# A change to a kernel

A Trainium2 kernel in raw Bass. Each change is traced through the code before it is run; then its result is given, and at the end why.

## The inputs

From the reference program:

~~~python
kernel_name = 'mk_vit_tower_postln_d2_tok_img256_r4_8ef08d'
~~~

The reference program's inputs, by name, type and shape:

~~~text
x: float32 [64, 1, 84, 84]
L0_tok_W: float32 [7, 64]
L0_tok_b: float32 [64]
L0_attn_Q: float32 [64, 64]
L0_attn_K: float32 [64, 64]
L0_attn_V: float32 [64, 64]
L0_ffn_Wr: float32 [64, 8]
L0_ffn_br: float32 [8]
L0_ffn_W1: float32 [8, 64, 64]
L0_ffn_b1: float32 [8, 64]
L0_ffn_g1: float32 [8, 64]
L0_ffn_be1: float32 [8, 64]
L0_ffn_m1: float32 [8, 64]
L0_ffn_v1: float32 [8, 64]
L0_ffn_W2: float32 [8, 64, 64]
L0_ffn_b2: float32 [8, 64]
L0_ffn_g2: float32 [8, 64]
L0_ffn_be2: float32 [8, 64]
L0_ffn_m2: float32 [8, 64]
L0_ffn_v2: float32 [8, 64]
L0_ffn_Wo: float32 [8, 64, 64]
L0_ffn_bo: float32 [8, 64]
L1_attn_E: float32 [64, 256]
L1_attn_Dx: float32 [256, 64]
L1_attn_Dy: float32 [256, 64]
L1_ffn_W_gat: float32 [64, 16]
L1_ffn_att_src: float32 [4, 4]
L1_ffn_att_dst: float32 [4, 4]
L1_ffn_b_gat: float32 [16]
L1_ffn_ln_gamma: float32 [16]
L1_ffn_ln_beta: float32 [16]
L1_ffn_W1: float32 [4, 64, 128]
L1_ffn_b1: float32 [4, 128]
L1_ffn_W2: float32 [4, 128, 64]
L1_ffn_b2: float32 [4, 64]
L1_ffn_edge_index: int32 [2, 262144]
~~~

## The kernel

This version passes the check below. Parts that the changes do not touch are left out, as marked.

~~~python
from contextlib import ExitStack
import numpy as np
import concourse.bass as bass
from concourse import mybir
ALU = mybir.AluOpType
ACT = mybir.ActivationFunctionType
F32 = mybir.dt.float32
BF16 = mybir.dt.bfloat16
I32 = mybir.dt.int32
AX_X = mybir.AxisListType.X
B, IMG = 64, 84
T, D = 64, 64
NTOK = B * T
P = 128
NC = NTOK // P
TILE = 512
NT = NTOK // TILE
# ... lines 18 to 22 left out
EXP1, HID1 = 4, 128
HEADS = 4
# ... lines 25 to 47 left out
KEY_BITS = 17
KEY_SET = 1 << KEY_BITS
KEY_LOW = 9
PART = 256
# ... lines 52 to 104 left out
class Steps:
    def __init__(self, eng, sem, base=0):
        self.eng, self.sem, self.base, self.n = eng, sem, base, 0
    def then(self, ins):
        self.mark(ins)
        self.wait()
    def wait(self):
        self.eng.wait_ge(self.sem, self.base + self.n)
# ... lines 113 to 116 left out
    def mark(self, ins):
        ins.then_inc(self.sem, 1)
        self.n += 1
        return self.n
# ... lines 121 to 125 left out
    st.sb = lambda name, shape, dt=F32: st.enter_context(nc.sbuf_tensor(name, shape, dt))
# ... lines 127 to 129 left out
    G.semaphores.append(nc.alloc_semaphore(name=name))
# ... lines 131 to 135 left out
    G.semaphores = []
LG = 4
LC = NC // LG
class LayerNorm:
# ... lines 140 to 177 left out
    def root(self, act, eps):
        act.wait_ge(self.sum_ready, 1)
        act.activation(self.std[:, :], self.sum[:, :], ACT.Sqrt, bias=eps, scale=1.0 / D).then_inc(self.std_ready, 1)
# ... lines 181 to 185 left out
    own.then(dve.scalar_tensor_tensor(out=x, in0=total.unsqueeze(len(shape) - 1).to_broadcast(shape), scalar=-1.0 / D,
                                      in1=x, op0=ALU.mult, op1=ALU.add))
# ... lines 188 to 191 left out
class ToFeatures:
# ... lines 193 to 207 left out
    def scalar(self, act, G):
        for g in range(0, NG, 2):
            act.wait_ge(self.turned, g + 1)
            act.copy(self.dst[:, g * TILE:(g + 1) * TILE], self.bank(G, g)[:, :]).then_inc(self.kept_act, 1)
    def vector(self, dve, G):
        for g in range(1, NG, 2):
            dve.wait_ge(self.turned, g + 1)
            dve.tensor_copy(self.dst[:, g * TILE:(g + 1) * TILE], self.bank(G, g)[:, :]).then_inc(self.kept_dve, 1)
# ... lines 216 to 220 left out
def tokens_and_counts(nc, G, A):
    with stage(nc, G) as st:
        X = st.sb("images", [IMG, B, IMG])
# ... lines 224 to 228 left out
        bias = st.sb("embed_b", [P, 1])
# ... lines 230 to 244 left out
        left = st.sb("left_keys", [P, 8])
# ... lines 246 to 265 left out
        with nc.Block() as block:
# ... lines 267 to 277 left out
            def _(act):
# ... lines 279 to 291 left out
                act.activation(G.keys[:, CAND:CAND + EW], srcf[:, :], ACT.Copy, bias=-1.0).then_inc(float_s, 1)
# ... lines 293 to 365 left out
            def _(dve):
# ... lines 367 to 381 left out
                dve.tensor_reduce(near_n[:, :], tmp[:, :], AX_X, ALU.add).then_inc(near_s, 1)
# ... lines 383 to 415 left out
                dve.max(left[:, :], near[:, :]).then_inc(left_s, 1)
# ... lines 417 to 453 left out
def attention0_and_sort(nc, G, A):
    with stage(nc, G) as st:
# ... lines 456 to 481 left out
        iota = G.iota[:, 0:P]
# ... lines 483 to 509 left out
        iota_s, c_in, none_s, none_in = st.sem("iota_s"), st.sem("later_in"), st.sem("empty_ready"), st.sem("emptied")
# ... lines 511 to 520 left out
        with nc.Block() as block:
            @block.gpsimd
            def _(pool):
                pool.iota(G.iota[:, :], [[1, SENT_RANKS]], base=0, channel_multiplier=0,
                          allow_small_or_imprecise_dtypes=True).then_inc(iota_s, 1)
# ... lines 526 to 554 left out
            def _(pe):
# ... lines 556 to 587 left out
                pe.wait_ge(hv_act, NT)
# ... lines 589 to 626 left out
                for k in range(4):
                    pe.wait_ge(t_act, NT)
# ... lines 629 to 635 left out
            def _(act):
                act.wait_ge(g_mm, 1)
                act.copy(GT[:, :], G.bank[0][:, 0:D]).then_inc(g_kept, 1)
                for g in range(NG):
                    act.wait_ge(z_mm, g + 1)
                    act.copy(Z[:, g * TILE:(g + 1) * TILE], G.bank[4 + g][:, :]).then_inc(z_act, 1)
# ... lines 642 to 658 left out
            def _(dve):
# ... lines 660 to 668 left out
                dve.wait_ge(iota_s, 1)
                m, n = batch_rounds(G, dve)
                wide = dve.value_load(G.wide[0:1, 0:1], min_val=0, max_val=1)
                def rounds_of(o, b, work):
# ... lines 673 to 676 left out
                    for js in ASKED:
# ... lines 678 to 683 left out
                        with dve.If(m - b * RB < j + 1):
                            dve.wait_ge(o.sem, o.base + at)
                            dve.sem_inc(o.sem, o.n - at)
                def sort_batch(o, b):
# ... lines 688 to 698 left out
                    for is_wide, keys in ((0, cand), (1, both)):
# ... lines 700 to 702 left out
                        with dve.If(wide < 1) if is_wide else dve.If(wide > 0):
                            dve.wait_ge(o.sem, o.base + at)
# ... lines 705 to 723 left out
                with dve.Fori(0, n) as b:
# ... lines 725 to 743 left out
                    for js in ASKED:
# ... lines 745 to 749 left out
                        with dve.If(m - b * RB < js[0] + 1):
                            dve.wait_ge(own, o.base + here)
# ... lines 752 to 769 left out
                    o.mark(dve.tensor_scalar(G.key_low[:, :], G.key_low[:, :], -float(1 << KEY_LOW - 1), None, ALU.add))
# ... lines 771 to 790 left out
                    with dve.If(n - b > 1):
                        sort_batch(o, b + 1)
                        dve.sem_inc(seen_dve, 1)
                    with dve.If(n - b < 2):
                        dve.wait_ge(own, o.base + at)
# ... lines 796 to 806 left out
                f.then(dve.tensor_scalar(tmax[:, :], tmx[:, :], float(PART), 1.0, ALU.min, ALU.max))
                f.mark(dve.tensor_scalar(over[:, 0:1], r_f[:, :], float(ALWAYS), None, ALU.is_gt))
                f.mark(dve.tensor_scalar(over[:, 1:2], tmx[:, :], float(SENT_RANKS), None, ALU.is_gt))
# ... lines 810 to 824 left out
                for k in range(4):
                    c = slice(8 * k, 8 * k + 8)
                    dve.wait_ge(o_mm, k + 1)
                    oa.then(dve.tensor_tensor(R[:, c, :], G.bank[k][:, :].rearrange("p (c d) -> p c d", d=D),
                                             rinv[:, c].unsqueeze(2).to_broadcast([P, 8, D]), ALU.mult))
# ... lines 830 to 832 left out
class Experts0Weights:
    def __init__(self, st):
        self.W1 = st.sb("e0_w1", [P, NPAIR, P])
# ... lines 836 to 843 left out
        self.par = {n: st.sb("e0_" + n, [P, NPAIR]) for n in ("b1", "g1", "be1", "m1", "v1", "A1", "B1", "t1")}
        self.par |= {n: st.sb("e0_" + n, [P, 2, NPAIR]) for n in ("b2", "g2", "be2", "m2", "v2", "A2", "B2", "t2", "low2")}
        self.scale = st.sb("e0_a2_diagonal", [P, NPAIR, P])
        self.bias = st.sb("e0_b2_by_expert", [P, NPAIR, EXP0])
# ... lines 848 to 851 left out
    def load(self, A, sp):
        w1 = A["L0_ffn_W1"].rearrange("e d h -> d e h")
        wo = A["L0_ffn_Wo"].rearrange("(q e) h d -> e h q d", e=2)
        for n in ("b1", "g1", "be1", "m1", "v1"):
# ... lines 856 to 860 left out
        for u in range(2):
            sp.dma_start(self.W1[rows_of(u), :, :].rearrange("d q (e h) -> d (q e) h", e=2), w1).then_inc(self.loaded, 16)
# ... lines 863 to 869 left out
    def roots(self, act):
        act.wait_ge(self.bn_in, 320)
        act.wait_ge(self.var_s, 1)
        act.activation(self.par["t1"][:, :], self.par["v1"][:, :], ACT.Sqrt, bias=self.eps[:, 0:1]).then_inc(self.std_s, 1)
        act.activation(self.par["t2"][:, :, :], self.par["v2"][:, :, :], ACT.Sqrt, bias=self.eps[:, 0:1]
                       ).then_inc(self.std_s, 1)
    def constants(self, dve):
# ... lines 877 to 879 left out
        o.mark(dve.memset(self.bias[:, :, :], 0.0))
# ... lines 881 to 883 left out
        centre(dve, o, self.bo[:, :].unsqueeze(1), self.bo_sum[:, :], [EXP0, 1, D])
    def fold(self, dve, ident):
# ... lines 886 to 896 left out
        for q in range(NPAIR):
            o.mark(dve.tensor_scalar(self.scale[:, q, :], ident[:, :], self.par["A2"][:, 0, q:q + 1], None, ALU.mult))
            for e in range(2):
                o.mark(dve.tensor_copy(self.bias[rows_of(e), q, 2 * q + e:2 * q + e + 1],
                                       self.par["B2"][rows_of(e), 0, q:q + 1]))
        o.wait()
def experts0(nc, G, A):
    w = G.e0
    with stage(nc, G) as st:
# ... lines 906 to 913 left out
        H1 = st.sb("e0_h1", [P, 2, 2, TILE])
        H2w = st.sb("e0_h2w", [P, 2, 2, NPAIR, TILE])
# ... lines 916 to 925 left out
        tf = ToFeatures(st, "ln1_turn", G.tm, G.hT, ln.normed)
        mean_sq = st.sb("mean_square_of_ln1", [P, NC])
        G.middle_written = st.sem("slots_written_1")
# ... lines 929 to 934 left out
        a2_rows, logits, bias = G.bank[5][:, 0:NPAIR * D], G.bank[4][:, 0:EXP0], G.bank[5][:, 256:256 + D]
        gates_t, bo_b2, gate_rows = G.bank[4][0:EXP0, P:2 * P], G.bank[6][0:EXP0, 0:D], G.bank[6][:, :]
        sent = G.bank[7][:, 0:2 * SENT_RANKS]
        with nc.Block() as block:
# ... lines 939 to 942 left out
            def _(pe):
                def layer1(n):
# ... lines 945 to 947 left out
                    for u in range(2):
                        r = rows_of(u)
                        pe.matmul(G.bank[2 * (n % 2) + u][:, :], w.W1[r, q, :], G.hT[r, g * TILE:(g + 1) * TILE],
# ... lines 951 to 986 left out
                for q in range(NPAIR):
                    pe.matmul(bo_b2, w.bias[:, q, :], w.Wo[:, 0, q, :], start=(q == 0), stop=False)
# ... lines 989 to 1005 left out
                pe.matmul(bias, gT[:, :], bo2[:, :], start=True, stop=True).then_inc(bias_mm, 1)
# ... lines 1007 to 1020 left out
            def _(act):
                def relu1(n):
                    for u in range(2):
# ... lines 1024 to 1027 left out
                        act.activation(H1[:, n % 2, u, :], G.bank[2 * (n % 2) + u][:, :], ACT.Relu,
                                       bias=w.par["B1"][:, q:q + 1], scale=w.par["A1"][:, q:q + 1]).then_inc(l1_s, 1)
                relu1(0)
                act.wait_ge(neg_s, 1)
                act.activation(gate[:, :], logits, ACT.Exp, bias=gm[:, 0:1], accum_out=gs[:, 0:1]).then_inc(exp_s, 1)
# ... lines 1033 to 1044 left out
            def _(dve):
                o = Steps(dve, own)
                def make(q):
                    if q >= SEND_BUFS:
                        dve.wait_ge(sent_s, q - SEND_BUFS + 1)
                    for i in range(SEND):
                        t = q * SEND + i
                        for k, key in enumerate((G.key_high, G.key_low)):
                            ins = dve.tensor_scalar(place[:, q % SEND_BUFS, i, k, :], G.iota[:, :], G.rank[:, t:t + 1],
                                                    key[:, t:t + 1], ALU.is_equal, ALU.mult)
                    ins.then_inc(made_s, 1)
                o.then(dve.tensor_reduce(feat[:, 0, :], G.hT[:, :].rearrange("d (b f) -> d f b", f=T), AX_X, ALU.add))
# ... lines 1057 to 1066 left out
                dve.tensor_reduce(gm[:, :], logits, AX_X, ALU.max, negate=True).then_inc(neg_s, 1)
# ... lines 1068 to 1075 left out
                dve.tensor_copy(bias_kept[:, :], bias).then_inc(kept_s, 1)
                dve.wait_ge(kept_s, 1)
                make(2)
                def gated(n, u):
                    g, q = n // NPAIR, n % NPAIR
                    dve.wait_ge(l2_mm, 2 * n + u + 1)
                    dve.scalar_tensor_tensor(
                        out=H2w[:, g % 2, u, q, :].rearrange("p (b f) -> p b f", f=T),
                        in0=G.bank[4 + u][:, :].rearrange("p (b f) -> p b f", f=T), scalar=w.par["low2"][:, u, q:q + 1],
                        in1=wrep[:, u, q, :].unsqueeze(1).to_broadcast([P, TILE // T, T]), op0=ALU.max, op1=ALU.mult
                        ).then_inc(gw_s, 1)
                for n in range(N):
# ... lines 1088 to 1093 left out
                    if g == 0:
                        c = slice(q * GC, (q + 1) * GC)
                        dve.tensor_tensor(G.tm[:, c, :], G.tm[:, c, :],
                                          bias_kept[:, :].unsqueeze(1).to_broadcast([P, GC, D]),
# ... lines 1098 to 1109 left out
                o.then(dve.scalar_tensor_tensor(out=G.raw[:, 0:SENT_RANKS], in0=sent[:, 0:SENT_RANKS],
                                                scalar=float(1 << KEY_LOW), in1=sent_low[:, :], op0=ALU.mult, op1=ALU.add))
                o.then(dve.tensor_scalar(G.raw[:, 0:SENT_RANKS], G.raw[:, 0:SENT_RANKS],
                                         float(KEY_SET - (1 << KEY_LOW - 1)), None, ALU.add))
# ... lines 1114 to 1117 left out
def load_list(G, A, eng, k, to, list_in):
    eng.dma_start(to[:, :], A["slots"].rearrange("(p s) o -> p (s o)", p=P)[:, bass.ds(k * PART, PART)]
                  ).then_inc(list_in, 16)
def sort_list(G, dve, o, rounds, seen=None):
    for j in rounds:
        top = G.sorted[:, 8 * j:8 * j + 8]
# ... lines 1124 to 1129 left out
def read_list(G, dve, o):
    o.then(dve.tensor_copy(G.key_i[:, :], G.sorted[:, :]))
    o.mark(dve.tensor_scalar(G.place_i[:, :], G.key_i[:, :], 12, None, ALU.arith_shift_right))
    o.then(dve.tensor_scalar(G.src_i[:, :], G.key_i[:, :], NTOK - 1, None, ALU.bitwise_and))
# ... lines 1134 to 1136 left out
def attention1(nc, G, A):
    with stage(nc, G) as st:
# ... lines 1139 to 1143 left out
        X = st.sb("state_x", [P, NH2, NTOK])
        CH = [NC, P]
        u = st.sb("step_sums", CH)
        first = st.sb("step_is_first", CH)
# ... lines 1148 to 1163 left out
        att = st.sb("gat_att", [P, 2, HEADS * EXP1])
        wa = st.sb("gat_w_att", [P, 2, HEADS * EXP1])
        w_in, wg_s, tab_mm, tab_s = (st.sem("gat_weights_in"), st.sem("gat_w_ready"), st.sem("table_mm"),
                                     st.sem("table_kept"))
        G.table_out = st.sem("table_out")
# ... lines 1169 to 1181 left out
        ta = ToFeatures(st, "a_turn", xa, G.hT, lna.x_ready, bank0=4)
        th = ToFeatures(st, "ln3_turn", G.tm, G.hT, lnh.normed)
        with nc.Block() as block:
# ... lines 1185 to 1193 left out
            def _(sp):
# ... lines 1195 to 1201 left out
                for i, n in enumerate((A["L1_ffn_att_src"], A["L1_ffn_att_dst"])):
                    sp.dma_start(att[:, i, :], n.rearrange("(o h) e -> o (h e)", o=1).to_broadcast([P, 16])
# ... lines 1204 to 1207 left out
                sp.dma_start(A["table"].rearrange("(c p) f -> p c f", p=P), G.tab[:, :, :]).then_inc(G.table_out, 16)
            @block.tensor
            def _(pe):
# ... lines 1211 to 1220 left out
                for k in range(NG):
                    for g in range(NH2):
                        for u in range(2):
# ... lines 1224 to 1226 left out
                            pe.matmul(G.bank[n % 4][:, :], DxT[r, g * P:(g + 1) * P], G.hT[r, k * TILE:(k + 1) * TILE],
# ... lines 1228 to 1232 left out
                def spread(k):
                    for i in range(CPT):
                        c = k * CPT + i
                        ins = pe.matmul(G.bank[2 * (k % 2) + i // 2][:, (i % 2) * 2 * P:(i % 2 + 1) * 2 * P],
                                        G.ident[0:NC, c:c + 1].to_broadcast([NC, P]),
# ... lines 1238 to 1241 left out
                for k in range(NT):
# ... lines 1243 to 1251 left out
                    if k + 2 < NT:
# ... lines 1253 to 1261 left out
                for k in range(NG):
                    ta.wait_group(pe, k)
                    for g in range(NH2):
                        for u in range(2):
# ... lines 1266 to 1270 left out
                            pe.matmul(G.bank[n % 8][:, :], DyT[r, g * P:(g + 1) * P], G.hT[r, k * TILE:(k + 1) * TILE],
# ... lines 1272 to 1285 left out
                for i in range(NC // 2):
                    for u in range(2):
                        r = rows_of(u)
                        ins = pe.matmul(G.bank[4 + u][:, i * ROW:(i + 1) * ROW], G.hT[r, i * P:(i + 1) * P], Wg[r, :],
# ... lines 1290 to 1292 left out
            def _(act):
                for n in range(2 * NT):
                    if n == 4:
                        act.activation(v_std[:, :], G.mean_sq[:, :], ACT.Sqrt, bias=G.ln_eps[:, 0:1]
# ... lines 1297 to 1308 left out
            def _(dve):
# ... lines 1310 to 1314 left out
                for g in range(LG):
                    c = slice(g * LC, (g + 1) * LC)
                    dve.tensor_tensor(lnv[:, c, :], G.tm[:, c, :], v_rate[:, c].unsqueeze(2).to_broadcast([P, LC, D]),
# ... lines 1318 to 1321 left out
                o.then(dve.tensor_tensor(wa[:, :, :], att[:, :, :], Wg[:, 0:16].unsqueeze(1).to_broadcast([P, 2, 16]),
                                         ALU.mult))
                dve.tensor_reduce(Wg[:, 16:24], wa[:, :, :].rearrange("d s (h e) -> d (s h) e", e=EXP1), AX_X,
# ... lines 1325 to 1328 left out
                o.mark(dve.memset(first[:, :], 1.0))
                o.wait()
                o.then(dve.memset(first[:, ::T], 0.0))
# ... lines 1332 to 1335 left out
                o.then(dve.tensor_tensor_scan(peak[:, :], first[:, :], u[:, :], 0.0, ALU.mult, ALU.max))
                o.then(dve.tensor_scalar(small[:, :], peak[:, :], L1_EPS, DECAY / L1_EPS - 1.0, ALU.is_lt, ALU.mult))
                o.mark(dve.tensor_copy(by_image(gain, 1, 5), by_image(small, 0, 4)))
                o.mark(dve.scalar_tensor_tensor(out=by_image(gain, 5, T), in0=by_image(peak, 0, T - 5), scalar=0.0,
                                                in1=by_image(small, 4, T - 1), op0=ALU.is_equal, op1=ALU.mult))
# ... lines 1341 to 1351 left out
                o.then(dve.scalar_tensor_tensor(out=rates[:, 1, :], in0=rates[:, 0, :], scalar=DECAY, in1=first[:, :],
                                                op0=ALU.mult, op1=ALU.mult))
                dve.sem_inc(rate_s, 1)
                def mask(k):
                    dve.wait_ge(st_mm, k + 1)
                    dve.tensor_tensor(SM[:, k * CPT:(k + 1) * CPT, :],
                                      G.bank[4 + k % 4][:, :].rearrange("p (c t) -> p c t", t=P),
                                      decay[:, :].unsqueeze(1).to_broadcast([P, CPT, P]), ALU.mult).then_inc(sm_s, 1)
                for k in range(NT):
                    dve.wait_ge(spread_mm, k + 1)
                    for h in range(2):
                        bank = G.bank[2 * (k % 2) + h]
                        r3 = bank[:, :].rearrange("p (c r t) -> p c r t", c=2, r=2)
                        x3 = [X[:, g, k * TILE + h * 2 * P:k * TILE + (h + 1) * 2 * P].rearrange("p (c t) -> p c t", t=P)
# ... lines 1366 to 1377 left out
                mask(NT - 1)
# ... lines 1379 to 1383 left out
                for n in range(2 * NT):
# ... lines 1385 to 1412 left out
                for odd in range(2):
                    dve.wait_ge(tab_mm, 1)
                    dve.tensor_copy(G.tab[:, odd::2, :], G.bank[4 + odd][:, 0:NC // 2 * ROW].rearrange(
                        "p (c f) -> p c f", f=ROW)).then_inc(tab_s, 1)
def graph_fill(nc, G, A):
    with stage(nc, G) as st:
        slot = st.sb("fill_slot", [P, 8])
        full = st.sb("fill_full", [P, 8])
        f_i = st.sb("fill_full_i", [P, 8], I32)
        s_i = st.sb("fill_slot_i", [P, 8], I32)
        bin_i = st.sb("fill_bin", [P, 8], I32)
        idx = st.sb("fill_index", [P, 8], I32)
        minus = st.sb("fill_value", [P, 8])
        own, idx_s, out_s, iota_s = (st.sem("fill_dve_steps"), st.sem("fill_index_ready"), st.sem("fill_written"),
# ... lines 1427 to 1429 left out
        with nc.Block() as block:
            @block.gpsimd
            def _(pool):
                pool.iota(s_i[:, :], [[1, 8]], base=0, channel_multiplier=0).then_inc(iota_s, 1)
                pool.iota(bin_i[:, :], [[0, 8]], base=0, channel_multiplier=1).then_inc(iota_s, 1)
                n = pool.value_load(G.passes[0:1, 0:1], min_val=1, max_val=NEDGE // PART)
                with pool.If(n > 1):
                    with pool.Fori(0, (n - 1) * per) as i:
# ... lines 1438 to 1446 left out
            def _(dve):
                dve.wait_ge(iota_s, 2)
# ... lines 1449 to 1452 left out
                o.then(dve.tensor_scalar(slot[:, :], slot[:, :], float(PART), None, ALU.add))
                start, PER = o.n, 16
                n = dve.value_load(G.passes[0:1, 0:1], min_val=1, max_val=NEDGE // PART)
                with dve.If(n > 1):
                    with dve.Fori(0, (n - 1) * per) as i:
# ... lines 1458 to 1468 left out
def graph_and_experts(nc, G, A):
    with stage(nc, G) as st:
        sb, sem = st.sb, st.sem
        W1 = sb("e1_w1", [P, EXP1, HID1])
        b1 = sb("e1_b1", [HID1, EXP1])
        W2 = sb("e1_w2", [HID1, EXP1, D])
        b2 = sb("e1_b2", [P, EXP1 * D])
        W2s, b2s = sb("e1_w2_sum", [HID1, EXP1]), sb("e1_b2_sum", [P, EXP1])
# ... lines 1477 to 1484 stand in the diff
        cont = sb("same_as_before", [P, PART])
        contb = sb("same_as_after", [P, PART])
        mc = sb("before_penalty", [P, PART])
        mb = sb("after_penalty", [P, PART])
        endf = sb("segment_end", [P, NC])
        have = sb("node_has_edges", [P, NC])
        no = sb("no_edges_penalty", [P, NC])
        end_i = sb("segment_end_i", [P, NC], I32)
        Gt = G.gathered
        AS = sb("edge_src", [P, HEADS, PART])
        AD = sb("edge_dst", [P, HEADS, PART])
        MF = sb("edge_max", [P, HEADS, PART])
# ... lines 1497 to 1503 stand in the diff
        N = sb("node_rows", [P, NC, ROW])
        m_run = sb("node_max", [P, NC, HEADS])
        m_new = sb("node_max_new", [P, NC, HEADS])
        den = sb("node_den", [P, NC, HEADS])
# ... lines 1508 to 1511 left out
        gp = {n: sb("gat_" + n, [P, 16]) for n in ("bias", "gamma", "beta")}
        before = sb("expert_before", [P, 16])
        s1, s2, s3 = sb("gate_s1", [P, NC]), sb("gate_s2", [P, NC]), sb("gate_s3", [P, NC])
        sc, ex, rk = sb("gate_scores", [P, NC, EXP1]), sb("gate_exp", [P, NC, EXP1]), sb("gate_rank", [P, NC, EXP1])
        p1, p2 = sb("gate_pairs", [P, NC, EXP1, EXP1]), sb("gate_pairs2", [P, NC, EXP1, EXP1])
        list_ready = sem("list_ready")
        par_in, iota_s, own0, own = sem("gat_params_in"), sem("list_iotas"), sem("graph_dve_setup"), sem("graph_dve_steps")
# ... lines 1519 to 1527 left out
        def per_node(x, n):
            return x.unsqueeze(3).to_broadcast([P, NC, HEADS, n])
        def passes(eng):
            return eng.value_load(G.passes[0:1, 0:1], min_val=1, max_val=NEDGE // PART)
        with nc.Block() as block:
            @block.sync
            def _(sp):
                sp.wait_ge(G.table_out, 16)
                sp.dma_start(G.far[:, :], A["table"][FAR:FAR + 1, :].to_broadcast([P, ROW])).then_inc(far_in, 16)
                for u in range(2):
                    sp.dma_start(W1[rows_of(u), :, :], A["L1_ffn_W1"].rearrange("e d h -> d e h")).then_inc(e_in, 16)
                sp.dma_start(b1[:, :], A["L1_ffn_b1T"]).then_inc(e_in, 16)
                sp.dma_start(W2[:, :, :], A["L1_ffn_W2"].rearrange("e h d -> h e d")).then_inc(e_in, 16)
                sp.dma_start(b2[:, :], A["L1_ffn_b2"].rearrange("(o e) d -> o (e d)", o=1).to_broadcast([P, EXP1 * D])
                             ).then_inc(e_in, 16)
                for n, a in (("bias", A["L1_ffn_b_gat"]), ("gamma", A["L1_ffn_ln_gamma"]), ("beta", A["L1_ffn_ln_beta"])):
                    sp.dma_start(gp[n][:, :], a.rearrange("(o f) -> o f", o=1).to_broadcast([P, 16])).then_inc(par_in, 16)
                sp.dma_start(before[:, :], A["c_before"]).then_inc(par_in, 16)
                n = passes(sp)
                with sp.Fori(0, n) as k:
                    with sp.If(k > 0):
                        sp.wait_ge(list_free, k)
                        load_list(G, A, sp, k, G.raw, list_in)
                    sp.wait_ge(rows_s, k + 1)
# ... lines 1552 to 1558 stand in the diff
                pool.wait_ge(G.table_out, 16)
                pool.sem_inc(seen, 1)
                with pool.Fori(0, n) as k:
                    pool.wait_ge(list_ready, k + 1)
                    pool.sem_inc(seen, 1)
                    for g in range(fold):
                        with pool.If(m + k * fold > g):
# ... lines 1566 to 1574 left out
                                                ).then_inc(ends_in, 16)
            @block.tensor
            def _(pe):
                pe.wait_ge(e_in, 80)
                def layer1(n):
# ... lines 1580 to 1588 stand in the diff
                        pe.wait_ge(w2_s, 4)
                    pe.wait_ge(gelu_s, 2 * EXP1 * (g + 1))
                    for h in range(CPT):
                        n = g * CPT + h
                        if n >= 2:
                            pe.wait_ge(x_s, n - 1)
                        for u in range(2):
                            for e in range(EXP1):
                                ins = pe.matmul(G.bank[6 + n % 2][:, (u * EXP1 + e) * D:(u * EXP1 + e + 1) * D],
                                                HH[:, u, e, h * P:(h + 1) * P], W2[:, e, :], start=True, stop=True)
# ... lines 1599 to 1605 stand in the diff
                dve.wait_ge(l2_mm, n + 1)
                dve.tensor_tensor(G.xo[:, 2 * n:2 * n + 2, :], G.bank[6 + n % 2][:, :].rearrange("p (c f) -> p c f", c=2),
                                  b2[:, :].unsqueeze(1).to_broadcast([P, 2, EXP1 * D]), ALU.add).then_inc(x_s, 1)
            @block.scalar
            def _(act):
                act.wait_ge(nd_s, 1)
                act.activation(zz[:, 0:2, :, :], zz[:, 0:2, :, :], ACT.Exp).then_inc(ne_s, 1)
                act.wait_ge(e_in, 80)
                for n in range(NG * EXP1):
                    g, e = n // EXP1, n % EXP1
                    for u in range(2):
# ... lines 1617 to 1623 stand in the diff
                    act.wait_ge(dif_s, k + 1)
                    act.activation(Wt[:, :, :], Wt[:, :, :], ACT.Exp).then_inc(w_s, 1)
                    act.wait_ge(nd_s, k + 2)
                    act.activation(zz[:, 0:2, :, :], zz[:, 0:2, :, :], ACT.Exp).then_inc(ne_s, 1)
# ... lines 1628 to 1630 left out
                act.activation(s3[:, :], s2[:, :], ACT.Sqrt, bias=G.ln_eps[:, 0:1], scale=1.0 / 16).then_inc(std_b, 1)
# ... lines 1632 to 1634 left out
            def _(dve):
                o = Steps(dve, own0)
                dve.sem_inc(list_ready, 1)
                dve.sem_inc(sort_s, RPP)
                dve.wait_ge(e_in, 80)
                w = Steps(dve, w2_s)
# ... lines 1641 to 1647 stand in the diff
                o.mark(dve.memset(N[:, :, 16:20], 1.0))
                o.mark(dve.tensor_copy(N[:, :, 0:16], G.tab[:, :, 0:16]))
                o.mark(dve.tensor_copy(N[:, :, 20:24], G.tab[:, :, 16:20]))
                o.mark(dve.tensor_copy(den[:, :, :], G.n_far[:, :].unsqueeze(2).to_broadcast([P, NC, HEADS])))
                dve.wait_ge(far_in, 16)
                o.mark(dve.tensor_tensor(agg[:, :, :], G.n_far[:, :].unsqueeze(2).to_broadcast([P, NC, 16]),
                                         G.far[:, 0:16].unsqueeze(1).to_broadcast([P, NC, 16]), ALU.mult))
                o.then(dve.tensor_scalar(s1[:, :], G.n_far[:, :], 0.0, -BIG, ALU.is_equal, ALU.mult))
                o.then(dve.tensor_tensor(m_run[:, :, :], s1[:, :].unsqueeze(2).to_broadcast([P, NC, HEADS]),
                                         G.far[:, 16:20].unsqueeze(1).to_broadcast([P, NC, HEADS]), ALU.add))
                def merge(f, step):
                    f.then(dve.tensor_tensor(m_new[:, :, :], m_run[:, :, :], N[:, :, 20:24], ALU.max))
                    for i, m in enumerate((m_run[:, :, :], N[:, :, 20:24], m_new[:, :, :])):
                        f.mark(dve.tensor_tensor(lr[i][:, :, :], m, G.tab[:, :, 20:24], ALU.add))
# ... lines 1662 to 1676 left out
                                             per_node(zz[:, 0, :, :], 4), ALU.mult))
                    f.then(dve.tensor_tensor(t16[:, :, :].rearrange("p c (h e) -> p c h e", e=4),
                                             N[:, :, 0:16].rearrange("p c (h e) -> p c h e", e=4),
                                             per_node(zz[:, 1, :, :], 4), ALU.mult))
# ... lines 1681 to 1693 stand in the diff
                        sort_list(G, dve, r, range(PART // 8), seen_dve)
                        read_list(G, dve, r)
                        r.close(RPP)
                        dve.sem_inc(list_ready, 1)
                    f.then(dve.tensor_copy(loc[:, :], G.place_i[:, :]))
                    f.mark(dve.tensor_tensor(cont[:, 1:PART], loc[:, 1:PART], loc[:, 0:PART - 1], ALU.is_equal))
# ... lines 1700 to 1723 stand in the diff
                        f.mark(dve.tensor_tensor_scan(MF[:, h, :], mc[:, :], src_score[:, h, :], -BIG, ALU.add, ALU.max))
                        f.mark(dve.tensor_tensor_scan(MB[:, h, ::-1], mb[:, ::-1], src_score[:, h, ::-1], -BIG, ALU.add,
                                                      ALU.max))
                    f.wait()
                    f.then(dve.tensor_tensor(MF[:, :, :], MF[:, :, :], MB[:, :, :], ALU.max))
                    dve.wait_ge(x_s, 2 * NT)
                    f.mark(dve.tensor_copy(R[:, :, 20:24].rearrange("p n h -> p h n"), MF[:, :, :]))
                    f.mark(dve.tensor_tensor(AS[:, :, :], src_score, AD[:, :, :], ALU.add))
                    f.then(dve.tensor_tensor(MB[:, :, :], MF[:, :, :], AD[:, :, :], ALU.add))
                    f.mark(dve.scalar_tensor_tensor(out=AS[:, :, :], in0=AS[:, :, :], scalar=0.2, in1=AS[:, :, :],
                                                    op0=ALU.mult, op1=ALU.max))
                    f.then(dve.scalar_tensor_tensor(out=MB[:, :, :], in0=MB[:, :, :], scalar=0.2, in1=MB[:, :, :],
                                                    op0=ALU.mult, op1=ALU.max))
                    f.then(dve.tensor_tensor(Wt[:, :, :], AS[:, :, :], MB[:, :, :], ALU.subtract))
                    dve.sem_inc(dif_s, 1)
                    dve.wait_ge(w_s, k + 1)
                    for h in range(HEADS):
                        f.mark(dve.tensor_tensor(MSG[:, 4 * h:4 * h + 4, :],
                                                 Gt[:, :, 4 * h:4 * h + 4].rearrange("p n f -> p f n"),
                                                 Wt[:, h:h + 1, :].to_broadcast([P, 4, PART]), ALU.mult))
                    f.wait()
                    for q in range(16):
                        f.mark(dve.tensor_tensor_scan(R[:, :, q], cont[:, :], MSG[:, q, :], 0.0, ALU.mult, ALU.add))
                    for h in range(HEADS):
                        f.mark(dve.tensor_tensor_scan(R[:, :, 16 + h], cont[:, :], Wt[:, h, :], 0.0, ALU.mult,
# ... lines 1749 to 1752 left out
                    f.then(dve.tensor_tensor(N[:, :, :], N[:, :, :], have[:, :].unsqueeze(2).to_broadcast([P, NC, ROW]),
                                             ALU.mult))
                    f.then(dve.tensor_tensor(N[:, :, 20:24], N[:, :, 20:24],
                                             no[:, :].unsqueeze(2).to_broadcast([P, NC, HEADS]), ALU.add))
# ... lines 1757 to 1762 stand in the diff
                o.then(dve.reciprocal(den[:, :, :], den[:, :, :]))
                o.then(dve.tensor_tensor(agg[:, :, :].rearrange("p c (h e) -> p c h e", e=4),
                                         agg[:, :, :].rearrange("p c (h e) -> p c h e", e=4),
                                         per_node(den[:, :, :], 4), ALU.mult))
                o.then(dve.tensor_tensor(agg[:, :, :], agg[:, :, :], gp["bias"][:, :].unsqueeze(1).to_broadcast(b16),
                                         ALU.add))
                o.then(dve.tensor_reduce(s1[:, :], agg[:, :, :], AX_X, ALU.add))
                o.then(dve.scalar_tensor_tensor(out=agg[:, :, :], in0=s1[:, :].unsqueeze(2).to_broadcast(b16),
# ... lines 1771 to 1773 left out
                o.then(dve.tensor_reduce(s2[:, :], t16[:, :, :], AX_X, ALU.add))
# ... lines 1775 to 1777 left out
                o.then(dve.tensor_tensor(agg[:, :, :], agg[:, :, :], s1[:, :].unsqueeze(2).to_broadcast(b16), ALU.mult))
                o.then(dve.tensor_tensor(agg[:, :, :], agg[:, :, :], gp["gamma"][:, :].unsqueeze(1).to_broadcast(b16),
                                         ALU.mult))
                o.then(dve.tensor_tensor(agg[:, :, :], agg[:, :, :], gp["beta"][:, :].unsqueeze(1).to_broadcast(b16),
                                         ALU.add))
                o.then(dve.tensor_reduce(sc[:, :, :], agg[:, :, :].rearrange("p c (h e) -> p c e h", e=4), AX_X,
                                         ALU.add))
                o.then(dve.tensor_scalar(sc[:, :, :], sc[:, :, :], 1.0 / HEADS, None, ALU.mult))
                other = sc[:, :, :].unsqueeze(2).to_broadcast([P, NC, EXP1, EXP1])
                mine = sc[:, :, :].unsqueeze(3).to_broadcast([P, NC, EXP1, EXP1])
                o.mark(dve.tensor_tensor(p1[:, :, :, :], other, mine, ALU.is_gt))
                o.mark(dve.tensor_tensor(p2[:, :, :, :], other, mine, ALU.is_equal))
                o.then(dve.tensor_reduce(s1[:, :], sc[:, :, :], AX_X, ALU.max))
                o.mark(dve.tensor_tensor(p2[:, :, :, :].rearrange("p c e f -> p c (e f)"),
                                         p2[:, :, :, :].rearrange("p c e f -> p c (e f)"),
                                         before[:, :].unsqueeze(1).to_broadcast(b16), ALU.mult))
                o.then(dve.tensor_tensor(sc[:, :, :], sc[:, :, :], s1[:, :].unsqueeze(2).to_broadcast([P, NC, EXP1]),
# ... lines 1795 to 1797 left out
                o.then(dve.tensor_reduce(rk[:, :, :], p1[:, :, :, :], AX_X, ALU.add))
# ... lines 1799 to 1801 left out
                o.then(dve.tensor_reduce(s2[:, :], ex[:, :, :], AX_X, ALU.add))
                o.then(dve.reciprocal(s2[:, :], s2[:, :]))
                o.then(dve.tensor_tensor(G.gates[:, :, :], ex[:, :, :],
                                         s2[:, :].unsqueeze(2).to_broadcast([P, NC, EXP1]), ALU.mult))
def combine(nc, G, A):
    with stage(nc, G) as st:
# ... lines 1808 to 1812 left out
        def mix(eng, o, g):
            c = slice(g * LC, (g + 1) * LC)
            for e in range(EXP1):
                gate = G.gates[:, c, e:e + 1].to_broadcast([P, LC, D])
# ... lines 1817 to 1842 left out
def program(nc, A):
    A["slots"] = nc.dram_tensor("bin_slots", [NSLOT, 1], F32).ap()
    A["table"] = nc.dram_tensor("node_table", [NTOK, ROW], F32).ap()
    A["ends"] = nc.dram_tensor("segment_table", [P * PART, ROW], F32).ap()
    G = Shared()
    with stage(nc, G) as st:
        G.bank = [st.enter_context(nc.psum_tensor(f"bank{i}", [P, TILE], F32)) for i in range(8)]
        G.hT = st.sb("h_features", [P, NTOK // 2])
        G.ident = st.sb("ident", [P, P])
        G.ln_eps = st.sb("ln_eps", [P, 1])
        G.rounds = st.sb("sort_rounds", [P, 1], I32)
        G.wide = st.sb("keys_are_left", [P, 1], I32)
        G.batches = st.sb("sort_batches", [P, 1], I32)
        G.slot_key = st.sb("slot_key", [P, SORTED])
        G.slot_idx = st.sb("slot_index", [P, SORTED], I32)
        G.scatter_rounds = st.sb("scatter_rounds", [P, 1], I32)
        G.passes = st.sb("graph_passes", [P, 1], I32)
        G.groups = st.sb("first_groups", [P, 1], I32)
        G.n_bin = st.sb("n_bin", [P, 1])
        G.n_far = st.sb("n_far", [P, NC])
        G.mean_sq = st.sb("mean_square_of_tokens", [P, NC])
        G.keys = st.sb("edge_keys_then_tokens", [P, CAND + EW])
        G.tm = G.keys[:, 0:NC * D].rearrange("p (c d) -> p c d", d=D)
        tokens_and_counts(nc, G, A)
        G.raw = st.sb("list_raw", [P, PART])
        G.sorted = st.sb("list_sorted", [P, PART])
        G.key_i = st.sb("list_key_i", [P, PART], I32)
        G.place_i = st.sb("list_place_i", [P, PART], I32)
        G.src_i = st.sb("list_src_i", [P, PART], I32)
        with stage(nc, G) as early:
            G.iota = early.sb("ranks_iota", [P, SENT_RANKS], BF16)
# ... lines 1874 to 1880 left out
        G.gathered = st.sb("gathered", [P, PART, ROW])
        G.tab = st.sb("node_rows_own", [P, NC, ROW])
        attention1(nc, G, A)
        graph_fill(nc, G, A)
        G.far = st.sb("far_row", [P, ROW])
        G.gates = st.sb("gates", [P, NC, EXP1])
        G.xo = st.sb("expert_out", [P, NC, EXP1 * D])
# ... lines 1888 to 1893 left out
_BN = ["b1", "g1", "be1", "m1", "v1", "b2", "g2", "be2", "m2", "v2"]
# ... lines 1895 to 1921 left out
~~~

## The check

Each version is built for the chip and then run in the instruction-level simulator with its race detector on. The run must end, and the outputs must be finite and agree with the reference within bounds. A version can fail by a data race, a semaphore race, a deadlock, NaN or inf, wrong values, a read of memory that it has not written, or a refusal by the build. The simulator fills memory that was never written with NaN and refuses most reads of bytes that still belong to an earlier tile.

## Change 1, to the kernel above

~~~diff
--- before.py
+++ after.py
@@ -1477,8 +1477,7 @@
         e_in, far_in = sem("e1_weights_in"), sem("far_row_in")
         w2_s = sem("e1_out_weights_centred")
         l1_mm, gelu_s, l2_mm, x_s = sem("e1_l1_mm"), sem("e1_gelu"), sem("e1_l2_mm"), sem("e1_out_kept")
-        thr_i = sb("node_thresholds_i", [P, NC], I32)
-        thr = sb("node_thresholds", [P, NC])
+        nodes_i = sb("nodes_i", [P, NC], I32)
         row_i = sb("list_row_i", [P, NC], I32)
         rowf = sb("list_row", [P, NC])
         loc = sb("list_node", [P, PART])
@@ -1497,7 +1496,13 @@
         MB = sb("edge_max_back", [P, HEADS, PART])
         Wt = sb("edge_weight", [P, HEADS, PART])
         MSG = sb("edge_msg", [P, 16, PART])
-        ge = MSG[:, :, :].rearrange("p f n -> p (f n)").bitcast(BF16).rearrange("p (c n) -> p c n", c=NC)
+        at_node = MSG[:, :, :].rearrange("p f n -> p (f n)").bitcast(BF16).rearrange("p (c n) -> p c n", c=NC)
+        halves = sb("node_edges_by_place", [P, NC, PART // 2], BF16)
+        loc_b = sb("list_node_bf16", [P, PART], BF16)
+        nodes = sb("nodes_twice", [P, NC, 2], BF16)
+        counted = sb("node_edges", [P, NC])
+        ones_c = sb("ones_by_node", [P, NC])
+        own_score = [G.bank[4 + i][:, :].rearrange("p (h n) -> p h n", h=2) for i in range(2)]
         R = sb("segment_rows", [P, PART, ROW])
         HH = R[:, :, :].rearrange("p n f -> p (n f)")[:, 0:2 * EXP1 * TILE].rearrange("p (u e t) -> p u e t", u=2,
                                                                                       e=EXP1)
@@ -1552,7 +1557,7 @@
                     sp.dma_start(A["ends"].rearrange("(p s) f -> p s f", p=P), R[:, :, :]).then_inc(rows_out, 16)
             @block.gpsimd
             def _(pool):
-                pool.iota(thr_i[:, :], [[NTOK, NC]], base=KEY_SET, channel_multiplier=0).then_inc(iota_s, 1)
+                pool.iota(nodes_i[:, :], [[1, NC]], base=NC, channel_multiplier=0).then_inc(iota_s, 1)
                 pool.iota(row_i[:, :], [[0, NC]], base=0, channel_multiplier=PART).then_inc(iota_s, 1)
                 n = passes(pool)
                 m = pool.value_load(G.groups[0:1, 0:1], min_val=1, max_val=fold)
@@ -1580,9 +1585,9 @@
                     g, e = n // EXP1, n % EXP1
                     for u in range(2):
                         r = rows_of(u)
-                        if n >= 3:
-                            pe.wait_ge(gelu_s, 2 * (n - 3) + u + 1)
-                        pe.matmul(G.bank[2 * (n % 3) + u][:, :], W1[r, e, :], G.hT[r, g * TILE:(g + 1) * TILE], start=True,
+                        if n >= 2:
+                            pe.wait_ge(gelu_s, 2 * (n - 2) + u + 1)
+                        pe.matmul(G.bank[2 * (n % 2) + u][:, :], W1[r, e, :], G.hT[r, g * TILE:(g + 1) * TILE], start=True,
                                   stop=True).then_inc(l1_mm, 1)
                 def layer2(g):
                     if g == 0:
@@ -1599,7 +1604,7 @@
                         ins.then_inc(l2_mm, 1)
                 for n in range(NG * EXP1):
                     layer1(n)
-                    if n % EXP1 == 2 and n > EXP1:
+                    if n % EXP1 == 1 and n > EXP1:
                         layer2(n // EXP1 - 1)
                 layer2(NG - 1)
             def keep_experts(dve, n):
@@ -1617,7 +1622,7 @@
                         act.wait_ge(l1_mm, 2 * n + u + 1)
                         if g >= 1 and e == 0:
                             act.wait_ge(l2_mm, CPT * g)
-                        act.activation(HH[:, u, e, :], G.bank[2 * (n % 3) + u][:, :], ACT.Gelu, bias=b1[:, e:e + 1]
+                        act.activation(HH[:, u, e, :], G.bank[2 * (n % 2) + u][:, :], ACT.Gelu, bias=b1[:, e:e + 1]
                                        ).then_inc(gelu_s, 1)
                 n = passes(act)
                 with act.Fori(0, n) as k:
@@ -1641,7 +1646,8 @@
                 centre(dve, w, W2[:, :, :], W2s[:, :], [HID1, EXP1, D])
                 centre(dve, w, b2[:, :].rearrange("p (e d) -> p e d", d=D), b2s[:, :], [P, EXP1, D])
                 dve.wait_ge(iota_s, 2)
-                o.mark(dve.tensor_copy(thr[:, :], thr_i[:, :]))
+                o.mark(dve.tensor_copy(nodes[:, :, :], nodes_i[:, :].unsqueeze(2).to_broadcast([P, NC, 2])))
+                o.mark(dve.memset(ones_c[:, :], 1.0))
                 o.mark(dve.tensor_copy(rowf[:, :], row_i[:, :]))
                 o.mark(dve.memset(cont[:, 0:1], 0.0))
                 o.mark(dve.memset(contb[:, PART - 1:PART], 0.0))
@@ -1681,13 +1687,11 @@
                     f.mark(dve.tensor_tensor(den[:, :, :], den[:, :, :], lr[0][:, :, :], ALU.add))
                     f.then(dve.tensor_tensor(agg[:, :, :], agg[:, :, :], t16[:, :, :], ALU.add))
                 merge(o, 0)
-                for n in range(2 * NT):
-                    keep_experts(dve, n)
                 n = passes(dve)
                 m = dve.value_load(G.groups[0:1, 0:1], min_val=1, max_val=fold)
-                with dve.Fori(0, n) as k:
+                def one_pass(k, first):
                     f = Steps(dve, own, k * PER)
-                    with dve.If(k > 0):
+                    if not first:
                         r = Steps(dve, sort_s, k * RPP)
                         dve.wait_ge(list_in, 16 * k)
                         dve.sem_inc(seen_dve, 1)
@@ -1700,24 +1704,39 @@
                     f.then(dve.tensor_tensor(contb[:, 0:PART - 1], loc[:, 0:PART - 1], loc[:, 1:PART], ALU.is_equal))
                     f.mark(dve.tensor_scalar(mc[:, :], cont[:, :], 1.0, BIG, ALU.subtract, ALU.mult))
                     f.mark(dve.tensor_scalar(mb[:, :], contb[:, :], 1.0, BIG, ALU.subtract, ALU.mult))
-                    f.then(dve.tensor_tensor(ge[:, :, :], G.sorted[:, :].unsqueeze(1).to_broadcast([P, NC, PART]),
-                                             thr[:, :].unsqueeze(2).to_broadcast([P, NC, PART]), ALU.is_ge))
-                    f.then(dve.tensor_reduce(endf[:, :], ge[:, :, :], AX_X, ALU.add))
-                    f.mark(dve.tensor_tensor(have[:, 0:NC - 1], endf[:, 0:NC - 1], endf[:, 1:NC], ALU.is_gt))
-                    f.then(dve.tensor_scalar(have[:, NC - 1:NC], endf[:, NC - 1:NC], 0.0, None, ALU.is_gt))
+                    f.then(dve.tensor_copy(loc_b[:, :], loc[:, :]))
+                    f.then(dve.tensor_tensor(
+                        at_node[:, :, :].rearrange("p c (n i) -> p c n i", i=2),
+                        loc_b[:, :].rearrange("p (n i) -> p n i", i=2).unsqueeze(1).to_broadcast([P, NC, PART // 2, 2]),
+                        nodes[:, :, :].unsqueeze(2).to_broadcast([P, NC, PART // 2, 2]), ALU.is_equal))
+                    left = PART // 2
+                    f.then(dve.tensor_tensor(halves[:, :, :], at_node[:, :, 0:left], at_node[:, :, left:PART], ALU.add))
+                    while left > 2:
+                        left //= 2
+                        f.then(dve.tensor_tensor(halves[:, :, 0:left], halves[:, :, 0:left], halves[:, :, left:2 * left],
+                                                 ALU.add))
+                    f.then(dve.tensor_tensor(counted[:, :], halves[:, :, 0], halves[:, :, 1], ALU.add))
+                    f.mark(dve.tensor_scalar(have[:, :], counted[:, :], 0.0, None, ALU.is_gt))
+                    f.then(dve.tensor_tensor_scan(endf[:, ::-1], ones_c[:, :], counted[:, ::-1], 0.0, ALU.mult, ALU.add))
                     f.mark(dve.tensor_scalar(no[:, :], have[:, :], 1.0, BIG, ALU.subtract, ALU.mult))
                     f.then(dve.tensor_scalar(endf[:, :], endf[:, :], 1.0, 1.0, ALU.max, ALU.subtract))
                     f.then(dve.tensor_tensor(endf[:, :], endf[:, :], rowf[:, :], ALU.add))
                     f.then(dve.tensor_copy(end_i[:, :], endf[:, :]))
-                    f.then(dve.memset(AD[:, :, :], 0.0))
                     for c in range(NC):
-                        own_score = (Wt, MB)[c % 2]
                         for h in range(HEADS):
-                            f.mark(dve.tensor_scalar(own_score[:, h, :], loc[:, :], float(NC + c),
-                                                     G.tab[:, c, 20 + h:21 + h], ALU.is_equal, ALU.mult))
+                            to, score = own_score[h // 2][:, h % 2, :], G.tab[:, c, 20 + h:21 + h]
+                            if c == 0:
+                                f.mark(dve.tensor_scalar(to, at_node[:, c, :], score, None, ALU.mult))
+                            else:
+                                f.mark(dve.scalar_tensor_tensor(out=to, in0=at_node[:, c, :], scalar=score, in1=to,
+                                                                op0=ALU.mult, op1=ALU.add))
                         f.wait()
-                        f.mark(dve.tensor_tensor(AD[:, :, :], AD[:, :, :], own_score[:, :, :], ALU.add))
+                    for i in range(2):
+                        f.mark(dve.tensor_copy(AD[:, 2 * i:2 * i + 2, :], own_score[i]))
                     f.wait()
+                    if first:
+                        for i in range(2 * NT):
+                            keep_experts(dve, i)
                     dve.wait_ge(gat, m * 256 + k * (16 * PART))
                     src_score = Gt[:, :, 16:20].rearrange("p n h -> p h n")
                     for h in range(HEADS):
@@ -1757,6 +1776,10 @@
                     merge(f, k + 1)
                     dve.sem_inc(list_free, 1)
                     f.close(PER)
+                one_pass(0, True)
+                with dve.If(n > 1):
+                    with dve.Fori(1, n) as k:
+                        one_pass(k, False)
                 dve.wait_ge(par_in, 64)
                 b16 = [P, NC, 16]
                 o.then(dve.tensor_scalar(den[:, :, :], den[:, :, :], 1e-16, None, ALU.add))
~~~

### Trace

1. The diff, hunk by hunk.
   - `thr_i`/`thr` go; `nodes_i` [P, NC] int32 comes.
   - `ge` is renamed `at_node` (bf16 view of `MSG`). New are `halves`, `loc_b`, `nodes`, `counted`, `ones_c`, and `own_score`, a view of PSUM banks 4 and 5.
   - The gpsimd iota now gives NC..2NC-1.
   - `layer1` and the Gelu use banks `2 * (n % 2) + u`, with the wait at `n - 2`.
   - `layer2` is issued at `n % EXP1 == 1`.
   - Setup fills `nodes` and `ones_c`.
   - `keep_experts` moves into the first pass, and the loop becomes `one_pass(0, True)` plus `Fori(1, n)` under `If(n > 1)`.
   - Counts come from a bf16 tree and a reverse scan; `AD` comes from PSUM accumulation.

2. PSUM banks. P=128, NTOK=4096, NC=32, NT=8. `G.hT` has 2048 columns, so NG=4, and CPT=4. Layer 1 now uses banks 0..3, layer 2 banks 6 and 7. Does anything else in this stage touch 4 and 5? The printed PE and ACT code here does not. The previous user is `G.bank[4 + odd]` in `attention1`, copied by VectorE; `graph_fill` lies between, and VectorE itself issues the new accesses later. The Trainium skill's PSUM page says collisions go by bank and quadrant, so banks 4 and 5 used by VectorE beside 0..3 and 6..7 do not meet.

3. Reuse of banks 0..3. Matmul n, half u waits `gelu_s >= 2 * (n - 2) + u + 1`. For n=2, u=0 that is 1: the Gelu of (0,0), which read bank 0. For n=15, u=1 it is 28, the Gelu of (13,1), which read bank 3. ACT increments in (n,u) order, so each wait names the right reader.

4. Can the shorter ring deadlock? ACT at n=4 waits `l2_mm >= 4`, which is `layer2(0)`. PE issues layer1 0..5 and then `layer2(0)`. `layer1(4)` needs `gelu_s` 5 and 6 (n=2), `layer1(5)` needs 7 and 8 (n=3); neither needs the Gelu of n=4. `layer2(0)` needs `gelu_s >= 8`: met. `layer1(6)` needs the Gelu of n=4, released by `layer2(0)`. At n=9, `layer1(9)` needs the Gelu of n=7, under g=1, then `layer2(1)` follows. At n=13 the Gelu of n=11 needs `l2_mm >= 8`, already issued, then `layer2(2)`. The last `layer1(15)` needs the Gelu of n=13, released by `l2_mm` 12. The moved trigger is what keeps the chain open.

5. `layer2` also waits `x_s >= n - 1`, from `keep_experts`, now later on VectorE. What does VectorE wait for before reaching it? `merge(o, 0)` needs the Exp that ACT issues before its Gelu loop; after that only its own `f` steps appear. The waits on `gat`, `x_s`, and `w_s` come after the 16 calls. `l2_mm` reaches 16 and `x_s` 16 = 2*NT. ACT leaves its Gelu loop and then meets `dif_s`. No cycle.

6. `HH` aliases `R`. VectorE's first write to `R` is after `dve.wait_ge(x_s, 2 * NT)`, hence after every layer 2 matmul that read `HH`. The new code before it writes `MSG`, `halves`, `AD` and PSUM only. No overlap.

7. Pass structure. `one_pass(0, True)` has base 0, waits `w_s >= 1` and `gat >= m * 256`. For k=1, `Steps(dve, own, PER)` and `sort_s` base RPP match the initial `dve.sem_inc(sort_s, RPP)`. `list_ready` starts at 1 and is raised in each later pass; ACT, Pool and SP still run 0..n-1. `PER` is defined in omitted lines. The old section that changed had 4+1+160=165 counted steps; the new has loc_b 1, compare 1, first add 1, six halvings, counted 1, have 1, scan 1, 128 multiplies, two copies: 142. A `close(PER)` that had room still has it.

8. Shapes and exactness. `MSG` is 16*256 fp32, 8192 bf16 = 32*256. The compare has patterns [P, 32, 128, 2], three free dims, as `p1` has. Values: `key_i >> 12` for KEY_SET=1<<17 gives 32+c, at most 63; bf16 holds integers to 256. Tree: left 128, then 64, 32, 16, 8, 4, 2; each half holds at most 128, and `counted` is fp32. These are elementwise adds, not a reduction in bf16. Each in-place add has output equal to in0 and a disjoint in1, with `f.then` between.

9. Do the counts equal the old? Old `endf[c]` counted keys at or above KEY_SET + c*NTOK. The scan over `[::-1]` with ones sums `counted` from c=31 down to c, the same number. Old `have` compared neighbouring sums, which is `counted > 0`. `ones_c` is written under `o` and completed by the later `o.then` of `s1`.

10. Own score. At c=0 `tensor_scalar` writes all four [P, 256] pieces without reading PSUM, so no unwritten byte is read. For c=1..31 `scalar_tensor_tensor` has `in0` bf16 SBUF, one PSUM input, an SBUF pointer scalar and fp32 output. The PSUM page allows a single PSUM tensor input and 4-byte writes; both hold. `f.wait()` closes each c, which covers the same-engine read-after-write that the VectorE page warns of. For c=31 it closes before the copies, and two copies of [P, 2, 256] cover all of `AD`, so the dropped memset is not missed.

11. `MSG` as `at_node` across passes: the next compare follows several waited steps on `own`, counted past the previous pass. The write of `MSG` as messages comes after `f.wait()` and later `f.then`s. Closed.

12. Space. New: 8192+512+128+128+128 bytes, less 128 for `thr`: 8960 per partition. `CAND`, `EW` and `SORTED` are not printed, so no total can be formed. The printed tensors, with 32-KiB `xo` and 24-KiB `gathered` and `R`, come to roughly 170 to 175 KiB, which leaves room.

13. Weighing. The riskiest new access is the PSUM accumulation in banks 4 and 5; the bank index `2 * (n % 2) + u` and the per-c `f.wait()` close it. The `layer2` trigger at remainder 1 closes the deadlock question. The remaining doubts are the unprinted sizes and `Fori` starting at 1. The forecast is a pass.

Verdict before the run: it passes the check (chance of passing: 84 in 100).

### Result

The version passed the check. It also gave the right result on a Trainium2 chip.

## Why change 1 passed

A near version deadlocked:

~~~text
DeadlockException: Deadlock detected!
simulate(): machine quiescent with 26 timeline(s) still parked — deadlock:
  core 0 I-10852: parked on SemWait { wait: SyncWait { sync_type: semaphore, id: 212, ant_name: Some("segment_rows_out"), wait_mode: sem_ge_reg, wait_value: None, wait_reg: Some("Pool_tmp_10848") }, receive_overhead_ns: 8 }
  core 0 I-10975: parked on SemWait { wait: SyncWait { sync_type: semaphore, id: 195, ant_name: Some("e1_gelu"), wait_mode: sem_ge_imm, wait_value: Some(9), wait_reg: None }, receive_overhead_ns: 29 }
[cut]
~~~

From that version to this one:

~~~diff
--- before.py
+++ after.py
@@ -1605,5 +1605,5 @@
                 for n in range(NG * EXP1):
                     layer1(n)
-                    if n % EXP1 == 2 and n > EXP1:
+                    if n % EXP1 == 1 and n > EXP1:
                         layer2(n // EXP1 - 1)
                 layer2(NG - 1)
~~~

The risky place is the shorter ring of layer 1 banks. The change makes `layer1(n)` wait `2 * (n - 2) + u + 1` on `gelu_s`, while ACT at each new group (`g >= 1 and e == 0`) waits `pe.matmul` completions through `act.wait_ge(l2_mm, CPT * g)`. The tensor queue runs in program order, so `layer2(g)` must be issued before any `layer1` that needs the first Gelu of group g+1.

That first Gelu is n=4 for g=0, and `layer1(6)` is the matmul that needs it: 2*(6-2)+0+1 = 9. With `if n % EXP1 == 1 and n > EXP1:`, `layer2(0)` is issued after `layer1(5)`, whose own waits are 7 and 8 (Gelu of n=3), so the chain stays open.

In the near version the test is `== 2`, so `layer2(0)` follows `layer1(6)`. `layer1(6)` waits for `gelu_s` 9, the Gelu of n=4 waits for `l2_mm` 4, and `layer2(0)` sits behind `layer1(6)`. The message shows one side of this: a wait on `e1_gelu` with value 9. The wait on `l2_mm` is not in the printed part and follows from the code. The parked Pool wait on `segment_rows_out` is likely a consequence downstream.

In the kernel before the change the same `== 2` was safe because three bank pairs made `layer1(6)` wait only for 7 and 8, the Gelu of n=3. The rule comes from the code's waits and the in-order queue.

The trace in hindsight. The forecast was right. Step 4 decided it: it ran the ring with numbers, found that `layer1(6)` needs the Gelu of n=4, which needs `l2_mm >= 4`, and credited the moved trigger. The near version's value 9 confirms that count. Step 6 is wrong in its "only": before the wait on `x_s` the new code also writes `loc_b`, `counted`, `have`, `endf`, `no` and `end_i`. These are tensors apart from `R`, so its conclusion stands. Step 13 ranks the PSUM accumulation as riskiest and the trigger second; the near run points to the trigger.

Steps 7, 11 and 12 rest partly on left-out lines: the value of `PER`, the lines between the scans and `close`, and the unprinted sizes; the 170 to 175 KiB total was an estimate. The pass settles that the build has space, that the `Fori` from 1 builds, and that the step count holds for the passes that were run. Whether the body of that `Fori` ran depends on the run-time `n`, which is not printed.

To carry over. When a ring of banks between two engines is made shorter, recompute the first wait of each later producer and check that every instruction its consumer needs is issued ahead of it on the same in-order queue, here `layer2(g)` ahead of the `layer1` that waits on the next group's first Gelu.
